# Last-group tail reworked: output projection split over two free PSUM banks, a second row buffer laid over `soft`, one combined scatter of both expert choices, reordered Pool tail

A Trainium2 kernel in raw Bass, reviewed for correctness before it was run.

## The reference

~~~python
import numpy as np
import jax
import jax.numpy as jnp
def _softmax(x, axis=-1):
    return jax.nn.softmax(x, axis=axis)
def _gelu(x):
    return jax.nn.gelu(x, approximate=True)
def _silu(x):
    return jax.nn.silu(x)
def _sigmoid(x):
    return jax.nn.sigmoid(x)
def _layernorm(x, axis=-1, eps=1e-05):
    m = jnp.mean(x, axis=axis, keepdims=True)
    v = jnp.var(x, axis=axis, keepdims=True)
    return (x - m) / jnp.sqrt(v + eps)
def _scatter_add(tgt, idx, src, axis=0):
    return tgt.at[idx].add(src)
def _segment_sum(src, seg, n):
    return jax.ops.segment_sum(src, seg, n)
kernel_name = 'mk_audio_tower_d1_tok_audfeat1024_r4_a3ce44'
def setup_inputs(seed: int=0):
    np.random.seed(seed)
    _w = jnp.asarray
    def _rec_inputs():
        import jax
        import jax.numpy as jnp
        _rk = jax.random.key(seed)
        x = -0.000520686 + 1.00062 * jax.random.normal(jax.random.fold_in(_rk, 1), (64, 2, 4096), jnp.float32)
        return x
    x = _rec_inputs()
    def _L0_tok_setup():
        import jax, jax.numpy as jnp
        import numpy as np
        DS_RATE = 16
        key = jax.random.key(seed)
        ks = jax.random.split(key, 5)
        B, Cin, L = (64, 2, 4096)
        C_mid = 32
        embed_dim = 128
        X = jax.random.normal(ks[0], (B, Cin, L), dtype=jnp.float32)
        W_embed = jax.random.normal(ks[1], (C_mid, Cin, 7), dtype=jnp.float32) * 0.1
        b_embed = jax.random.normal(ks[2], (C_mid,), dtype=jnp.float32) * 0.1
        W_proj = jax.random.normal(ks[3], (embed_dim, C_mid * DS_RATE, 1), dtype=jnp.float32) * 0.05
        b_proj = jax.random.normal(ks[4], (embed_dim,), dtype=jnp.float32) * 0.05
        return {'X': X, 'W_embed': W_embed, 'b_embed': b_embed, 'W_proj': W_proj, 'b_proj': b_proj}
    _L0_tok_all = _L0_tok_setup()
    _L0_tok_in = {k: v for k, v in _L0_tok_all.items() if k in ('W_embed', 'b_embed', 'W_proj', 'b_proj')}
    del _L0_tok_all
    def _L0_attn_setup():
        import jax, jax.numpy as jnp
        import numpy as np
        BATCH, SEQ = (2, 512)
        D_MODEL, D_STATE, D_CONV, EXPAND = (256, 16, 4, 2)
        D_INNER = EXPAND * D_MODEL
        def _selective_scan(xc, delta, A, Bm, Cm):
            dA = jnp.exp(delta[..., None] * A)
            dBx = delta[..., None] * Bm[:, :, None, :] * xc[..., None]
            h0 = jnp.zeros((xc.shape[0], xc.shape[2], A.shape[1]), xc.dtype)
            def step(h, inp):
                dA_t, dBx_t, c_t = inp
                h = dA_t * h + dBx_t
                y = jnp.einsum('bdn,bn->bd', h, c_t)
                return (h, y)
            _, ys = jax.lax.scan(step, h0, (dA.swapaxes(0, 1), dBx.swapaxes(0, 1), Cm.swapaxes(0, 1)))
            return ys.swapaxes(0, 1)
        def _forward(x, W_in, conv_w, conv_b, W_xproj, w_dt, b_dt, A_log, D_param, W_out):
            xz = x @ W_in
            x_inner, z = jnp.split(xz, 2, axis=-1)
            xc = jax.lax.conv_general_dilated(x_inner.swapaxes(1, 2), conv_w, window_strides=(1,), padding=[(D_CONV - 1, 0)], dimension_numbers=('NCH', 'OIH', 'NCH'), feature_group_count=D_INNER) + conv_b[None, :, None]
            xc = jax.nn.silu(xc.swapaxes(1, 2))
            x_ssm = xc @ W_xproj
            delta_raw = x_ssm[..., :1]
            Bm = x_ssm[..., 1:1 + D_STATE]
            Cm = x_ssm[..., 1 + D_STATE:]
            delta = jax.nn.softplus(delta_raw * w_dt + b_dt)
            A = -jnp.exp(A_log)
            y = _selective_scan(xc, delta, A, Bm, Cm)
            y = y + xc * D_param
            y = y * jax.nn.silu(z)
            return y @ W_out
        key = jax.random.key(seed)
        ks = jax.random.split(key, 8)
        x = jax.random.normal(ks[0], (BATCH, SEQ, D_MODEL), jnp.float32)
        W_in = jax.random.normal(ks[1], (D_MODEL, 2 * D_INNER), jnp.float32) * D_MODEL ** (-0.5)
        conv_w = jax.random.normal(ks[2], (D_INNER, 1, D_CONV), jnp.float32) * D_CONV ** (-0.5)
        conv_b = jnp.zeros((D_INNER,), jnp.float32)
        W_xproj = jax.random.normal(ks[3], (D_INNER, 2 * D_STATE + 1), jnp.float32) * D_INNER ** (-0.5)
        w_dt = jax.random.normal(ks[4], (D_INNER,), jnp.float32)
        b_dt = jnp.zeros((D_INNER,), jnp.float32)
        A_log = jnp.log(jnp.tile(jnp.arange(1, D_STATE + 1, dtype=jnp.float32), (D_INNER, 1)))
        D_param = jnp.ones((D_INNER,), jnp.float32)
        W_out = jax.random.normal(ks[5], (D_INNER, D_MODEL), jnp.float32) * D_INNER ** (-0.5)
        return dict(x=x, W_in=W_in, conv_w=conv_w, conv_b=conv_b, W_xproj=W_xproj, w_dt=w_dt, b_dt=b_dt, A_log=A_log, D_param=D_param, W_out=W_out)
    _L0_attn_all = _L0_attn_setup()
    _L0_attn_in = {k: v for k, v in _L0_attn_all.items() if k in ('W_in', 'conv_w', 'conv_b', 'W_xproj', 'w_dt', 'b_dt', 'A_log', 'D_param', 'W_out')}
    del _L0_attn_all
    def _L0_ffn_setup():
        import jax, jax.numpy as jnp
        import numpy as np
        N_EXPERTS = 8
        TOP_K = 2
        key = jax.random.key(seed)
        ks = jax.random.split(key, 5)
        B, T, C, H, E = (4, 512, 256, 512, N_EXPERTS)
        scale = 0.02
        return {'x': jax.random.normal(ks[0], (B, T, C), dtype=jnp.float32), 'w_gate': jax.random.normal(ks[1], (C, E), dtype=jnp.float32) * scale, 'wi': jax.random.normal(ks[2], (E, C, H), dtype=jnp.float32) * scale, 'wg': jax.random.normal(ks[3], (E, C, H), dtype=jnp.float32) * scale, 'wo': jax.random.normal(ks[4], (E, H, C), dtype=jnp.float32) * scale}
    _L0_ffn_all = _L0_ffn_setup()
    _L0_ffn_in = {k: v for k, v in _L0_ffn_all.items() if k in ('w_gate', 'wi', 'wg', 'wo')}
    del _L0_ffn_all
    return {'x': x, 'L0_tok_W_embed': _L0_tok_in['W_embed'], 'L0_tok_b_embed': _L0_tok_in['b_embed'], 'L0_tok_W_proj': _L0_tok_in['W_proj'], 'L0_tok_b_proj': _L0_tok_in['b_proj'], 'L0_attn_W_in': _L0_attn_in['W_in'], 'L0_attn_conv_w': _L0_attn_in['conv_w'], 'L0_attn_conv_b': _L0_attn_in['conv_b'], 'L0_attn_W_xproj': _L0_attn_in['W_xproj'], 'L0_attn_w_dt': _L0_attn_in['w_dt'], 'L0_attn_b_dt': _L0_attn_in['b_dt'], 'L0_attn_A_log': _L0_attn_in['A_log'], 'L0_attn_D_param': _L0_attn_in['D_param'], 'L0_attn_W_out': _L0_attn_in['W_out'], 'L0_ffn_w_gate': _L0_ffn_in['w_gate'], 'L0_ffn_wi': _L0_ffn_in['wi'], 'L0_ffn_wg': _L0_ffn_in['wg'], 'L0_ffn_wo': _L0_ffn_in['wo']}
def reference(x, L0_tok_W_embed, L0_tok_b_embed, L0_tok_W_proj, L0_tok_b_proj, L0_attn_W_in, L0_attn_conv_w, L0_attn_conv_b, L0_attn_W_xproj, L0_attn_w_dt, L0_attn_b_dt, L0_attn_A_log, L0_attn_D_param, L0_attn_W_out, L0_ffn_w_gate, L0_ffn_wi, L0_ffn_wg, L0_ffn_wo):
    import jax
    import jax.numpy as jnp
    def _L0_tok_ref(X, W_embed, b_embed, W_proj, b_proj):
        import jax, jax.numpy as jnp
        import numpy as np
        DS_RATE = 16
        ds = DS_RATE
        h = jax.lax.conv_general_dilated(X, W_embed, window_strides=(1,), padding=((3, 3),), dimension_numbers=('NCH', 'OIH', 'NCH'))
        h = h + b_embed[None, :, None]
        B, C, L = h.shape
        Ld = L // ds
        h = h.reshape(B, C, Ld, ds).transpose(0, 3, 1, 2).reshape(B, ds * C, Ld)
        out = jnp.einsum('oc,bcl->bol', W_proj[:, :, 0], h) + b_proj[None, :, None]
        return out
    def _L0_attn_ref(x, W_in, conv_w, conv_b, W_xproj, w_dt, b_dt, A_log, D_param, W_out):
        import jax, jax.numpy as jnp
        import numpy as np
        BATCH, SEQ = (2, 512)
        D_MODEL, D_STATE, D_CONV, EXPAND = (256, 16, 4, 2)
        D_INNER = EXPAND * D_MODEL
        def _selective_scan(xc, delta, A, Bm, Cm):
            dA = jnp.exp(delta[..., None] * A)
            dBx = delta[..., None] * Bm[:, :, None, :] * xc[..., None]
            h0 = jnp.zeros((xc.shape[0], xc.shape[2], A.shape[1]), xc.dtype)
            def step(h, inp):
                dA_t, dBx_t, c_t = inp
                h = dA_t * h + dBx_t
                y = jnp.einsum('bdn,bn->bd', h, c_t)
                return (h, y)
            _, ys = jax.lax.scan(step, h0, (dA.swapaxes(0, 1), dBx.swapaxes(0, 1), Cm.swapaxes(0, 1)))
            return ys.swapaxes(0, 1)
        def _forward(x, W_in, conv_w, conv_b, W_xproj, w_dt, b_dt, A_log, D_param, W_out):
            xz = x @ W_in
            x_inner, z = jnp.split(xz, 2, axis=-1)
            xc = jax.lax.conv_general_dilated(x_inner.swapaxes(1, 2), conv_w, window_strides=(1,), padding=[(D_CONV - 1, 0)], dimension_numbers=('NCH', 'OIH', 'NCH'), feature_group_count=D_INNER) + conv_b[None, :, None]
            xc = jax.nn.silu(xc.swapaxes(1, 2))
            x_ssm = xc @ W_xproj
            delta_raw = x_ssm[..., :1]
            Bm = x_ssm[..., 1:1 + D_STATE]
            Cm = x_ssm[..., 1 + D_STATE:]
            delta = jax.nn.softplus(delta_raw * w_dt + b_dt)
            A = -jnp.exp(A_log)
            y = _selective_scan(xc, delta, A, Bm, Cm)
            y = y + xc * D_param
            y = y * jax.nn.silu(z)
            return y @ W_out
        return _forward(x, W_in, conv_w, conv_b, W_xproj, w_dt, b_dt, A_log, D_param, W_out)
    def _L0_ffn_ref(x, w_gate, wi, wg, wo):
        import jax, jax.numpy as jnp
        import numpy as np
        N_EXPERTS = 8
        TOP_K = 2
        B, T, C = x.shape
        E = w_gate.shape[-1]
        logits = jnp.einsum('btc,ce->bte', x, w_gate)
        gates = jax.nn.softmax(logits, axis=-1)
        topk_vals, topk_idx = jax.lax.top_k(gates, TOP_K)
        onehot = jax.nn.one_hot(topk_idx, E, dtype=x.dtype)
        combine = jnp.einsum('btk,btke->bte', topk_vals, onehot)
        x_flat = x.reshape(B * T, C)
        combine_flat = combine.reshape(B * T, E)
        out = jnp.zeros_like(x_flat)
        for e in range(E):
            up = x_flat @ wi[e]
            gate = x_flat @ wg[e]
            y = jax.nn.silu(gate) * up @ wo[e]
            out = out + combine_flat[:, e:e + 1] * y
        return out.reshape(B, T, C)
    h = _L0_tok_ref(x, L0_tok_W_embed, L0_tok_b_embed, L0_tok_W_proj, L0_tok_b_proj)
    h = h + _L0_attn_ref(_layernorm(h, axis=-1), L0_attn_W_in, L0_attn_conv_w, L0_attn_conv_b, L0_attn_W_xproj, L0_attn_w_dt, L0_attn_b_dt, L0_attn_A_log, L0_attn_D_param, L0_attn_W_out)
    h = h + _L0_ffn_ref(_layernorm(h, axis=-1), L0_ffn_w_gate, L0_ffn_wi, L0_ffn_wg, L0_ffn_wo)
    return h
_drawn_inputs = setup_inputs
def setup_inputs(seed=0):
    import zlib
    import numpy as np
    out = dict(_drawn_inputs(seed))
    spreads = {'L0_attn_conv_b': (0.0, 0.1), 'L0_attn_b_dt': (0.0, 0.1), 'L0_attn_D_param': (1.0, 0.2)}
    factors = {'L0_ffn_w_gate': 8.0,
     'L0_ffn_wi': 7.259,
     'L0_ffn_wg': 7.345,
     'L0_ffn_wo': 7.248,
     'L0_tok_b_embed': 4.922,
     'L0_tok_b_proj': 8.0}
    for name, (base, spread) in spreads.items():
        noise = np.random.default_rng([zlib.crc32(name.encode()), seed]).standard_normal(out[name].shape)
        drawn = base * np.exp(spread * noise) if base else spread * noise
        out[name] = jnp.asarray(drawn.astype(out[name].dtype))
    for name, factor in factors.items():
        out[name] = (out[name] * factor).astype(out[name].dtype)
    return out
~~~

## The kernel before

This version passed the check below.

Parts that the change does not touch are left out, as marked.

~~~python
from contextlib import ExitStack
import concourse.bass as bass
from concourse import mybir
ALU = mybir.AluOpType
ACT = mybir.ActivationFunctionType
AX_X = mybir.AxisListType.X
F32 = mybir.dt.float32
BF16 = mybir.dt.bfloat16
I32 = mybir.dt.int32
U32 = mybir.dt.uint32
P = 128
def audio_tower(nc, x, W_embed, b_embed, W_proj, b_proj, W_in, conv_w, conv_b, W_xproj, w_dt, b_dt, A_log,
                D_param, W_out, w_gate, wi, wg, wo, out):
    B, CI, L = x.shape
    CM, _, KW = W_embed.shape
    PAD = KW // 2
    T = W_proj.shape[0]
    DS = W_proj.shape[1] // CM
    C = L // DS
    WIN = DS + KW - 1
    KX = CI * WIN + 1
    DI = W_out.shape[0]
    NCH = DI // P
    NK = C // P
    S = A_log.shape[1]
    TAPS = conv_w.shape[2]
    R = 2 * S + 1
    E = w_gate.shape[1]
    H = wi.shape[2]
    NH = H // P
    GB = 4
    GT = GB * T
    G = B // GB
    NJ = DS * CM // P
    SPC = P // CM
    EPS = 1e-5
    ROW = C + 2
    TOKENS = B * T
    REG = TOKENS + P
    NT = -(-(2 * TOKENS // P + E - 1) // 4) * 4
    MW = 2 * NK * H + NH * C
    QN = 4
    NQ = S // QN
    UN = NCH * NQ
    HU = 2 * UN
    HC = HU // NCH
    assert T == P and GT == 512 and C == 256 and NCH == 4 and G % 2 == 0 and S == 16 and H == 512
    rows_dram = nc.dram_tensor("expert_rows", [E * REG + P, ROW], F32).ap()
    ssm_dram = nc.dram_tensor("ssm_rows", [G, R, GT], F32).ap()
    h_dram = nc.dram_tensor("h_saved_rows", [G, P, GB * C], F32).ap()
    with ExitStack() as ctx:
        def sb(name, shape, dt=F32):
            return ctx.enter_context(nc.sbuf_tensor(name, shape, dt))
        def sem(name):
            return ctx.enter_context(nc.semaphore(name))
# ... lines 56 to 78 left out
        SCN = NCH * GT
        arena = sb("arena", [P, E * MW])
        xc = [arena[:, i * SCN:(i + 1) * SCN].rearrange("p (c t) -> p c t", c=NCH) for i in range(2)]
        B_AT, C_AT, X_AT = 2 * SCN, 2 * SCN + S * GT, 2 * SCN + 2 * S * GT
# ... lines 83 to 93 left out
        XI = T + TAPS - 1
# ... lines 95 to 105 left out
        xn2t = xn[:, :, :].rearrange("p (k b) c -> p k (b c)", k=NK)
        stat = sb("stat", [P, 2, GB, 6])
        mv = sb("mv", [P, 2, GB, 2])
        veps = sb("veps", [P, 2, GB])
        rstd = sb("rstd", [P, 2, GB])
        negm = sb("negm", [P, 2, GB])
        shift = sb("shift", [P, 2, GB])
        lmax = sb("lmax", [P, GB])
        esum = sb("esum", [P, GB])
        einv = sb("einv", [P, GB])
        second = sb("second", [P, GB])
        esecond = sb("esecond", [P, GB])
        kmax = sb("kmax", [P, GB])
        oh = sb("oh", [P, 2, GB, E], BF16)
        slot = sb("slot", [P, 2, GB], U32)
        band = z[:, 0, 0:NJ * KX].rearrange("p (j k) -> p j k", j=NJ)
        e_last = z[0:1, 1, 0:KX]
        bp_row = z[0:1, 2, 0:T]
        wp_sb = z[:, 3, :]
        wpt = u[:, 0, :].rearrange("p (j t) -> p j t", j=NJ)
        ne = sb("ne", [1, E])
        ebase = sb("ebase", [P, E])
        jlim = sb("jlim", [1, TOKENS // P])
        tile_no = sb("tile_no", [1, NT])
        cmp1 = z[0:1, 0, 0:E * (TOKENS // P)].rearrange("p (e j) -> p e j", e=E)
        cmp2 = z[0:1, :, :].rearrange("p c t -> p (c t)")[:, 0:NT * E].rearrange("p (i e) -> p i e", e=E)
        cmp3 = u[0:1, :, :].rearrange("p c t -> p (c t)")[:, 0:NT * E].rearrange("p (i e) -> p i e", e=E)
        nt = sb("nt", [1, E])
        ones_e = sb("ones_e", [1, E])
        tend = sb("tend", [1, E])
        e_of, t_of, r_of, b_of = (hnew[0:1, i, 0:NT] for i in range(4))
# ... lines 137 to 139 left out
        XB = 4
# ... lines 141 to 148 left out
        psum = ctx.enter_context(nc.psum_tensor("psum", [P, 8, 512], F32))
# ... lines 150 to 153 left out
        ON_POOL = {13: hnew, 16: hres, 18: hnew, 21: xn, 23: h2, 26: xn}
        DONE_WITH = {16: 13, 19: 16, 22: 18, 23: 21, 26: 23, 29: 26}
        OWN = [k for k in range(HU) if k not in ON_POOL]
        NOWN, NPL = len(OWN), len(ON_POOL)
        nth_own = {k: i for i, k in enumerate(OWN)}
        nth_pool = {k: i for i, k in enumerate(ON_POOL)}
        SUMS = [k for at in range(HU) for k in (at, DONE_WITH.get(at)) if k in nth_own and k == at or k != at and k in ON_POOL]
        nth_sum = {k: i for i, k in enumerate(SUMS)}
        LAST_SUM = [max(nth_sum[k] for k in range(HC * c, HC * c + HC)) for c in range(NCH)]
# ... lines 163 to 237 left out
        o_full = sem("o_full")
        h2_ready = sem("h2_ready")
        h2_stored = sem("h2_stored")
        row_ready = sem("row_ready")
        t_full = sem("t_full")
        xn2t_ready = sem("xn2t_ready")
        l_full = sem("l_full")
        lsub_ready = sem("lsub_ready")
        lexp_ready = sem("lexp_ready")
        second_exp = sem("second_exp")
        mask_ready = sem("mask_ready")
        n_full = sem("n_full")
        slot_ready = sem("slot_ready")
        scattered = sem("scattered")
        second_set = sem("second_set")
        first_set = sem("first_set")
        tok_step = sem("tok_step")
        dv = sem("dv")
        padded = sem("padded")
        w_loaded = sem("w_loaded")
        tab_ready = sem("tab_ready")
        pad_ready = sem("pad_ready")
        tile_loaded = [sem(f"tile_loaded{i}") for i in range(XB)]
        xg_turned = sem("xg_turned")
        xgt_ready = sem("xgt_ready")
        meta_ready = sem("meta_ready")
        gate_full = sem("gate_full")
        up_full = sem("up_full")
        silu_ready = sem("silu_ready")
        act_ready = sem("act_ready")
        at_full = sem("at_full")
# ... lines 269 to 272 left out
        N_EMB = 2 + DS + SPC
        N_PAR = 6
        N_WTS = 3
        N_DIAG = NCH * (TAPS + 1)
        X_PER = 16 * 4 * GB
        ROUTER = 15
# ... lines 279 to 286 left out
        def load_windows(eng, g, batches):
            for b in batches:
                def win(first_row, rows_, cut, width):
                    at0 = first_row * DS - PAD + cut
                    src = x[bass.ds(g * GB + b, 1), :, at0:at0 + width]
# ... lines 292 to 302 left out
        def _(sp):
# ... lines 304 to 306 left out
            for s in range(DS):
                j, q = s // SPC, s % SPC
                dst = band[q * CM:(q + 1) * CM, j, 0:CI * WIN].rearrange("p (c w) -> p c w", c=CI)[:, :, s:s + KW]
                sp.dma_start(dst, W_embed).then_inc(s_emb, 16)
            for q in range(SPC):
                sp.dma_start(band[q * CM:(q + 1) * CM, :, KX - 1:KX],
# ... lines 313 to 415 left out
        def _(pool):
# ... lines 417 to 466 left out
            def make_dbx(g, k):
# ... lines 468 to 473 left out
                if g == 0 and k == 0:
                    two = u[:, 0, :].rearrange("p (a t) -> p a t", a=1).broadcast_to([P, 2, GT])
                    pool.tensor_tensor(dBx[0][:, 0:2, :], two, b_rep[:, 0:2, :], ALU.mult).then_inc(dbx_first, 1)
                    pool.tensor_tensor(dBx[0][:, 2:4, :], two, b_rep[:, 2:4, :], ALU.mult).then_inc(dbx_ready, 1)
                    return
                rep = u[:, c, :].rearrange("p (a t) -> p a t", a=1).broadcast_to([P, QN, GT])
                pool.tensor_tensor(dBx[k % 2], rep, b_rep[:, q * QN:(q + 1) * QN, :], ALU.mult).then_inc(dbx_ready, 1)
            def first_row(g):
                pool.wait_ge(slot_ready, g + 1)
                pool.wait_ge(row_ready, g + 1)
                pool.tensor_copy(row[:, :, C:C + 1].bitcast(I32), tokf[:, :].rearrange("p (b a) -> p b a", a=1))\
                    .then_inc(tok_step, 1)
# ... lines 486 to 488 left out
                pool.tensor_scalar(tokf[:, :], tokf[:, :], float(GT), 1.0, ALU.add, ALU.mult)
            def second_row(g):
                pool.wait_ge(scattered, 16 * (2 * GB * g + GB))
                pool.wait_ge(second_exp, g + 1)
                pool.tensor_tensor(row[:, :, C + 1:C + 2], einv[:, :].rearrange("p (b a) -> p b a", a=1),
                                   esecond[:, :].rearrange("p (b a) -> p b a", a=1), ALU.mult).then_inc(second_set, 1)
            def times_c(g, k):
                pool.wait_ge(scan_done, HU * g + k + 1)
# ... lines 497 to 499 left out
                state = ON_POOL[k][:, :, :].rearrange("p b c -> p (b c)")
                pool.tensor_tensor(state, state, flat(c_rep[:, 2 * j:2 * j + 2, :]), ALU.mult).then_inc(hc_pool, 1)
            def scatter(g, k, b0):
                if b0 == 0:
                    pool.wait_ge((first_set, second_set)[k], g + 1)
                for b in (b0, b0 + 1):
                    pool.indirect_dma_start(
                        out=rows_dram[:, :], out_offset=bass.IndirectOffsetOnAxis(ap=slot[:, k, b:b + 1], axis=0),
                        in_=row[:, b, :], in_offset=None).then_inc(scattered, 16)
            def step(g, par, first, second, more, last):
                add_delta(g, 0)
# ... lines 511 to 517 left out
                        add_delta(g, c)
                        make_u(g, par, c)
                    if not second:
                        if k == 1:
                            first_row(g - 2)
                        if k in (1, 2):
                            scatter(g - 2, 0, 2 * (k - 1))
                        if k == 4:
                            second_row(g - 2)
                        if k in (4, 5):
                            scatter(g - 2, 1, 2 * (k - 4))
                    if k == 7 and not first:
                        rsqrt(g - 1, 1, stat2, pow2)
                    if k in (8, 9, 10, 12, 13, 14):
                        times_c(g, {8: 13, 9: 16, 10: 18, 12: 21, 13: 23, 14: 26}[k])
            def scatter_group(g):
                first_row(g)
                scatter(g, 0, 0)
                scatter(g, 0, 2)
                second_row(g)
                scatter(g, 1, 0)
                scatter(g, 1, 2)
            def tail(g):
                scatter_group(g - 1)
                rsqrt(g, 1, stat2, pow2)
                scatter_group(g)
            pool.wait_ge(s_const, 9)
            rsqrt(0, 0, stat1, pow1)
            steps(step, tail)
            pool.wait_ge(h2_stored, 16 * G)
            def add_tile(i, k, first):
                pool.wait_ge(y_ready, i + 1)
                if not first:
                    pool.wait_ge(added, 16 * i)
                pool.sem_inc(passed, 1)
                pool.indirect_dma_start(
                    out=out.rearrange("b o l -> (b o) l"),
                    out_offset=bass.IndirectOffsetOnAxis(ap=tok_id[k][:, 0:1], axis=0), in_=yt[k % 2],
                    in_offset=None, bounds_check=TOKENS - 1, oob_is_err=False, compute_op=ALU.add).then_inc(added, 16)
            for k in range(XB):
                add_tile(k, k, k == 0)
# ... lines 559 to 562 left out
        def _(actq):
            actq.wait_ge(s_zero, 1)
            load_windows(actq, 0, (0, 1))
            actq.wait_ge(s_wpt, 1)
            actq.activation(wpt.rearrange("p j t -> p (j t)"), bank_a, ACT.Copy).then_inc(s_wptc, 1)
            actq.wait_ge(s_weff, 1)
            actq.activation(w_eff[:, :], bank_b[0:KX, 0:T], ACT.Copy).then_inc(s_weffc, 1)
            def evac_xt(g, m):
                actq.wait_ge(tx_full, 2 * g + m + 1)
                if m == 0:
                    ahead(actq, h2_ready, 2 * (g - 2))
                    ahead(actq, sum_done, HU * (g - 2) + nth_sum[16] + 1)
                nc.scalar.activation(xt[m], bank_a[0:KX, :], ACT.Copy).then_inc(tx_free, 1)
            def evac_h(g, m):
                actq.wait_ge(emb_full, 2 * g + m + 1)
# ... lines 578 to 580 left out
                dst = hnew[:, 2 * m:2 * m + 2, :].rearrange("p b c -> p (b c)")
                nc.scalar.activation(dst, bank_a, ACT.Copy).then_inc(emb_free, 1)
            def norm1(g, part):
                if part == 0:
# ... lines 585 to 593 left out
            def evac_xnt(g, k):
                actq.wait_ge(xnt_full, NK * g + k + 1)
                nc.scalar.activation(xnt[:, k, :], bank_a, ACT.Copy).then_inc(xnt_free, 1)
            def evac_xi(g, c, bank=bank_a):
                actq.wait_ge(xi_full, NCH * g + c + 1)
                ahead(actq, conv_full, NCH * g + c - 1)
                nc.scalar.activation(xi[c % 2][:, :, TAPS - 1:XI], bank.rearrange("p (b t) -> p b t", b=GB), ACT.Copy)\
                    .then_inc(xi_done, 1)
            def evac_conv(g, par, c, bank=bank_a):
                actq.wait_ge(conv_full, NCH * g + c + 1)
                if c == 0:
# ... lines 605 to 638 left out
            def evac_ssm(g):
                actq.wait_ge(ssm_full, g + 1)
                ahead(actq, ssm_stored, 16 * g)
                nc.scalar.activation(ssm_sb[:, :], bank_a[0:R, :], ACT.Copy).then_inc(ssm_done, 1)
            def softplus_abs(g, c):
                if c == 0:
# ... lines 645 to 648 left out
            def softplus_exp(g):
                actq.wait_ge(abs_ready, NCH * (g + 1) - 1)
                nc.scalar.activation(soft[:, :, :], soft[:, :, :], ACT.Exp, scale=-1.0).then_inc(sexp_ready, 1)
            def softplus_ln(g):
                actq.wait_ge(sexp_ready, g + 1)
                nc.scalar.activation(soft[:, :, :], soft[:, :, :], ACT.Ln, bias=1.0).then_inc(ln_ready, 1)
            def softplus_relu(g, c):
                ahead(actq, u_ready, NCH * (g - 1) + c + 1)
# ... lines 657 to 659 left out
            def evac_z(g, c):
                actq.wait_ge(z_full, NCH * g + c + 1)
                ahead(actq, gate_done, NCH * (g - 1) + c + 1)
                nc.scalar.activation(z[:, c, :], bank_a, ACT.Copy).then_inc(z_free, 1)
            def silu_z(g):
                actq.wait_ge(z_free, NCH * (g + 1))
                nc.scalar.activation(z[:, :, :], z[:, :, :], ACT.Silu).then_inc(z_ready, 1)
            def exps(g, k):
                c, j = k // HC, k % HC
                if j == 0:
                    actq.wait_ge(delta_ready, NCH * g + c + 1)
                if k >= 2 and k - 2 in ON_POOL:
                    actq.wait_ge(scan_done, HU * g + k - 1)
# ... lines 673 to 683 left out
                    last = nc.scalar.activation(o, d, ACT.Exp, scale=a_neg[:, c, n:n + 1])
                last.then_inc(dA_ready, 1)
            def norm2(g, part):
                if part == 0:
                    actq.wait_ge(pow2, g + 1)
                    ahead(actq, scattered, 16 * 2 * GB * g)
                for b in (2 * part, 2 * part + 1):
                    last = nc.scalar.activation(row[:, b, 0:C], h2[:, b, :], ACT.Identity, scale=rstd[:, 1, b:b + 1],
                                                bias=shift[:, 1, b:b + 1])
                if part == 1:
                    last.then_inc(row_ready, 1)
            def evac_xn2t(g, k):
                actq.wait_ge(t_full, NK * g + k + 1)
                actq.wait_ge(sum_done, HU * g + nth_sum[26] + 1)
                nc.scalar.activation(xn2t[:, k, :], bank_b, ACT.Copy).then_inc(xn2t_ready, 1)
            def router_exp(g):
                actq.wait_ge(lsub_ready, g + 1)
                nc.scalar.activation(r_ex, r_sub, ACT.Exp).then_inc(lexp_ready, 1)
            def second_gate(g):
                actq.wait_ge(dv, ROUTER * g + 7)
                ahead(actq, second_set, g)
                nc.scalar.activation(esecond[:, :], second[:, :], ACT.Exp).then_inc(second_exp, 1)
            def front():
                for m in range(2):
                    evac_xt(0, m)
                for m in range(2):
                    evac_h(0, m)
                actq.wait_ge(s_par, 16 * N_PAR)
                actq.activation(a_neg[:, :, :], a_neg[:, :, :], ACT.Exp).then_inc(s_aexp, 1)
                norm1(0, 0)
                norm1(0, 1)
# ... lines 715 to 769 left out
                            evac_xt(g + 2, k - 22)
                        if k in (24, 25):
                            evac_h(g + 2, k - 24)
                    if not last:
                        if k in (23, 24, 25, 26):
                            softplus_abs(g + 1, k - 23)
                        if k == 27:
                            softplus_exp(g + 1)
                        if k == 28:
                            softplus_ln(g + 1)
                        if k in (26, 29, 30):
                            softplus_relu(g + 1, (26, 29, 30).index(k))
                        if k in (29, 30, 31):
                            evac_z(g + 1, k - 29)
            def tail(g):
                norm2(g, 0)
                norm2(g, 1)
                evac_xn2t(g, 0)
                evac_xn2t(g, 1)
                router_exp(g)
                second_gate(g)
            actq.wait_ge(s_zero, 2)
            front()
            actq.wait_ge(s_diag, N_DIAG + 1)
            exps(0, 0)
            softplus_exp_rest()
            evac_z(0, 1)
            steps(step, tail)
            def evac_x(i, k):
                actq.wait_ge(xg_turned, i + 1)
                if not (isinstance(i, int) and i < 2):
                    actq.wait_ge(up_full, i - 1)
                nc.scalar.activation(xgt[k % 2], px[:, 0:C], ACT.Copy).then_inc(xgt_ready, 1)
            def silu(i, k):
                actq.wait_ge(gate_full, i + 1)
                if not (isinstance(i, int) and i < 2):
                    actq.wait_ge(act_ready, i - 1)
                nc.scalar.activation(sg[k % 2], pg[k % 2], ACT.Silu).then_inc(silu_ready, 1)
            def weigh(i, k):
                actq.wait_ge(y_full, i + 1)
                actq.wait_ge(meta_ready, i + 1)
                if not (isinstance(i, int) and i < 2):
                    actq.wait_ge(added, 16 * (i - 1))
                nc.scalar.activation(yt[k % 2], py[k % 2], ACT.Copy, scale=tok_w[k][:, 0:1]).then_inc(y_ready, 1)
            def tiles(i, first, last):
                for k in range(XB):
# ... lines 816 to 827 left out
        def _(dve):
# ... lines 829 to 840 left out
            dve.wait_ge(s_band0, 4)
            dve.memset(pad_row[:, C:C + 1].bitcast(I32), TOKENS).then_inc(s_set, 1)
            def stats(which, src):
                for b in range(GB):
                    ins = nc.vector.bn_stats(stat[:, which, b, :], src[:, b, :])
# ... lines 846 to 855 left out
            def stats2(g):
                dve.wait_ge(h2_ready, 2 * g + 2)
                ahead(dve, pow2, g)
                stats(1, h2)
            def scan(g, k):
# ... lines 861 to 870 left out
                else:
                    out_ = h
                nc.vector.tensor_tensor_scan(out_, h, src, 0.0, ALU.mult, ALU.add).then_inc(scan_done, 1)
            def state_free(g, k):
                if k == 13:
                    dve.wait_ge(xn_ready, min(g + 2, G))
                    dve.wait_ge(h_saved, 16 * min(g + 2, G))
                if k == 16:
                    if g == 0:
                        dve.wait_ge(emb_free, 4)
                    else:
                        dve.wait_ge(h2_ready, 2 * g)
                if k == 18:
                    dve.wait_ge(sum_done, HU * g + nth_sum[13] + 1)
# ... lines 885 to 892 left out
            def times_c(g, k):
# ... lines 894 to 896 left out
                dve.wait_ge(scan_done, HU * g + k + 1)
                if k < HC and (k % 2 == 0 or k - 1 in ON_POOL):
                    dve.wait_ge(c_loaded[k // 2], 16 * (g + 1))
                if n >= 2:
                    dve.wait_ge(sum_done, HU * g + nth_sum[OWN[n - 2]] + 1)
                else:
                    ahead(dve, sum_done, HU * (g - 1) + nth_sum[OWN[NOWN + n - 2]] + 1)
                nc.vector.tensor_tensor(flat(hc[n % 2][:, :, :]), flat(dA[k % 2]), flat(c_rep[:, 2 * j:2 * j + 2, :]),
                                        ALU.mult).then_inc(hc_ready, 1)
            def gate_y(g, c):
                dve.wait_ge(sum_done, HU * g + LAST_SUM[c] + 1)
                if c == 0:
                    dve.wait_ge(z_ready, g + 1)
                    ahead(dve, o_full, 2 * g)
                nc.vector.tensor_tensor(yz[:, c, :], yacc[c % 2], z[:, c, :], ALU.mult).then_inc(gate_done, 1)
            def residual(g, m):
                dve.wait_ge(o_full, 2 * g + m + 1)
                if m == 0:
                    dve.wait_ge(hres_loaded, 16 * (g + 1))
                    ahead(dve, h2_stored, 16 * g)
                    ahead(dve, row_ready, g)
                dst = h2[:, 2 * m:2 * m + 2, :].rearrange("p b c -> p (b c)")
                src = hres[:, 2 * m:2 * m + 2, :].rearrange("p b c -> p (b c)")
                nc.vector.tensor_tensor(dst, bank_b, src, ALU.add).then_inc(h2_ready, 1)
            def after(g, k):
                dve.wait_ge(dv, ROUTER * g + k)
            def bc(ap):
                return ap.rearrange("p (b a) -> p b a", a=1).broadcast_to([P, GB, E])
            def router_max(g):
                dve.wait_ge(l_full, g + 1)
                logits = bank_b[:, 0:GB * E].rearrange("p (b e) -> p b e", b=GB)
                nc.vector.tensor_reduce(lmax[:, :], logits, AX_X, ALU.max).then_inc(dv, 1)
            def router_sub(g):
                after(g, 1)
                logits = bank_b[:, 0:GB * E].rearrange("p (b e) -> p b e", b=GB)
                nc.vector.tensor_tensor(r_sub, logits, bc(lmax[:, :]), ALU.subtract).then_inc(lsub_ready, 1)
            def first_keys(g):
                dve.wait_ge(lexp_ready, g + 1)
                nc.vector.scalar_tensor_tensor(out=r_key, in0=r_sub, scalar=0.0, in1=key_w[:, :, :],
                                               op0=ALU.is_ge, op1=ALU.mult).then_inc(dv, 1)
            def largest_key(g, n):
                after(g, n)
# ... lines 939 to 942 left out
            def without_first(g):
                after(g, 4)
                nc.vector.scalar_tensor_tensor(out=r_rest, in0=oh[:, 0, :, :], scalar=-1.0e30, in1=r_sub,
                                               op0=ALU.mult, op1=ALU.add).then_inc(dv, 1)
            def exp_sum(g):
                nc.vector.tensor_reduce(esum[:, :], r_ex, AX_X, ALU.add).then_inc(dv, 1)
            def second_max(g):
                after(g, 5)
                ahead(dve, second_exp, g)
                nc.vector.tensor_reduce(second[:, :], r_rest, AX_X, ALU.max).then_inc(dv, 1)
            def exp_inverse(g):
                after(g, 6)
                ahead(dve, second_set, g)
                nc.vector.reciprocal(einv[:, :], esum[:, :]).then_inc(dv, 1)
            def second_equal(g):
                after(g, 7)
                nc.vector.tensor_tensor(r_eq, r_rest, bc(second[:, :]), ALU.is_equal).then_inc(dv, 1)
            def second_keys(g):
                after(g, 9)
                nc.vector.tensor_tensor(r_key, r_eq, key_w[:, :, :], ALU.mult).then_inc(dv, 1)
            def positions(g):
                dve.wait_ge(n_full, g + 1)
                earlier = bank_b[:, 0:GB * E].rearrange("p (b e) -> p b e", b=GB)
                cb_ = counts[:, :].rearrange("p (a e) -> p a e", a=1).broadcast_to([P, GB, E])
                nc.vector.tensor_tensor(r_pos, earlier, cb_, ALU.add).then_inc(dv, 1)
            def new_counts(g):
                after(g, 12)
# ... lines 970 to 976 left out
            def slots(g):
                after(g, 14)
                nc.vector.tensor_reduce(r_slot, r_at, AX_X, ALU.add).then_inc(dv, 1)
            def slots_out(g):
                after(g, 15)
                nc.vector.tensor_copy(slot[:, :, :], r_slot).then_inc(slot_ready, 1)
            def front():
# ... lines 984 to 994 left out
                for c in range(NCH):
                    dve.tensor_scalar(diag_d[:, c, :], ident[:, :], dpar[:, c:c + 1], None, ALU.mult).then_inc(s_diag, 1)
                dve.wait_ge(s_diag, N_DIAG + 1)
                stats1(1)
# ... lines 999 to 1041 left out
                            without_first(g - 1)
                            exp_sum(g - 1)
                        if k == 24:
                            second_equal(g - 1)
                        if k == 25:
                            largest_key(g - 1, 10)
                        if k == 28:
                            new_counts(g - 1)
                            chosen_positions(g - 1)
                        if k == 29:
                            slots_out(g - 1)
                    if k == 29 and more:
                        stats1(g + 2)
            def tail(g):
                gate_y(g, NCH - 1)
                residual(g, 0)
                residual(g, 1)
                stats2(g)
                aggregate(g, 1, stat2)
                router_max(g)
                router_sub(g)
                first_keys(g)
                largest_key(g, 2)
                one_hot(g, 3, 0, dv)
                without_first(g)
                exp_sum(g)
                second_max(g)
                exp_inverse(g)
                second_equal(g)
                second_keys(g)
                largest_key(g, 10)
                one_hot(g, 11, 1, mask_ready)
# ... lines 1074 to 1080 left out
            base = ROUTER * G
            dve.wait_ge(slot_ready, G)
            nc.vector.tensor_copy(pad_at[:, :], counts[0:1, :]).then_inc(pad_ready, 1)
            nc.vector.tensor_tensor(ne[:, :], counts[0:1, :], ebase[0:1, :], ALU.subtract).then_inc(dv, 1)
            dve.wait_ge(dv, base + 1)
            J = TOKENS // P
# ... lines 1087 to 1089 left out
            dve.wait_ge(dv, base + 2)
            nc.vector.tensor_reduce(nt[:, :], cmp1, AX_X, ALU.add).then_inc(dv, 1)
            dve.wait_ge(dv, base + 3)
            nc.vector.tensor_tensor_scan(tend[:, :], ones_e[:, :], nt[:, :], 0.0, ALU.mult, ALU.add).then_inc(dv, 1)
            dve.wait_ge(dv, base + 4)
            te_b = tend[:, :].rearrange("p (a e) -> p a e", a=1).broadcast_to([1, NT, E])
# ... lines 1096 to 1098 left out
            dve.wait_ge(dv, base + 5)
            nc.vector.tensor_reduce(e_of, cmp2, AX_X, ALU.add).then_inc(dv, 1)
            nc.vector.tensor_tensor(cmp3, cmp2, nt_b, ALU.mult).then_inc(dv, 1)
            dve.wait_ge(dv, base + 7)
            nc.vector.tensor_reduce(t_of, cmp3, AX_X, ALU.add).then_inc(dv, 1)
            dve.wait_ge(dv, base + 8)
            nc.vector.tensor_tensor(r_of, tile_no[:, :], t_of, ALU.subtract).then_inc(dv, 1)
            nc.vector.tensor_scalar(b_of, e_of, float(REG), None, ALU.mult).then_inc(dv, 1)
            dve.wait_ge(dv, base + 10)
            nc.vector.scalar_tensor_tensor(out=r_of, in0=r_of, scalar=float(P), in1=b_of,
                                           op0=ALU.mult, op1=ALU.add).then_inc(dv, 1)
            dve.wait_ge(dv, base + 11)
            nc.vector.tensor_scalar(tab[:, 1, 0:NT], r_of, float(E * REG), None, ALU.min).then_inc(dv, 1)
            nc.vector.tensor_scalar(tab[:, 0, 0:NT], e_of, float(E - 1), None, ALU.min).then_inc(dv, 1)
            dve.wait_ge(dv, base + 13)
            dve.sem_inc(tab_ready, 1)
            def meta(i, k):
                dve.wait_ge(tile_loaded[k], (16 * (i // XB + 1)) if isinstance(i, int) else (i - k) * (16 // XB) + 16)
                if not (isinstance(i, int) and i < XB):
                    dve.wait_ge(added, 16 * (i - XB + 1))
# ... lines 1119 to 1143 left out
        def _(pe):
# ... lines 1145 to 1191 left out
            def project_x_first(c):
# ... lines 1193 to 1196 left out
                project(c, emb_pair[c % 2]).then_inc(xi_full, 1)
            def conv(g, c, part, bank=bank_a):
                if part == 0:
                    pe.wait_ge(xi_done, NCH * g + c + 1)
# ... lines 1201 to 1223 left out
            def project_z(g, c, embedded):
# ... lines 1225 to 1227 left out
                else:
                    pe.wait_ge(z_free, NCH * g + c)
                project(NCH + c).then_inc(z_full, 1)
            def skip(g, par, c):
                ahead(pe, gate_done, NCH * g + c - 1)
                nc.tensor.matmul(yacc[c % 2], diag_d[:, c, :], xc[par][:, c, :], start=True, stop=False).then_inc(skip_done, 1)
            def add_state(g, k):
                if k in ON_POOL:
# ... lines 1236 to 1242 left out
                    last = nc.tensor.matmul(yacc[c % 2], ident[:, :], state[:, i, :], start=False,
                                            stop=(nth_sum[k] == LAST_SUM[c] and i == 1))
                last.then_inc(sum_done, 1)
            def project_out(g, m, b):
                if m == 0 and b == 0:
                    pe.wait_ge(gate_done, NCH * (g + 1))
                    ahead(pe, slot_ready, g)
                if m == 1 and b == 0:
                    pe.wait_ge(h2_ready, 2 * g + 1)
                t0 = (2 * m + b) * T
                for c in range(NCH):
                    last = nc.tensor.matmul(bank_b[:, b * C:(b + 1) * C], yz[:, c, t0:t0 + T], w_out_sb[:, c, :],
                                            start=(c == 0), stop=(c == NCH - 1))
                if b == 1:
                    last.then_inc(o_full, 1)
            def turn_row(g, k):
                if k == 0:
                    pe.wait_ge(row_ready, g + 1)
                    pe.wait_ge(h2_ready, 2 * g + 2)
                else:
                    pe.wait_ge(xn2t_ready, NK * g + k)
                for b in range(GB):
                    last = nc.tensor.transpose(bank_b[:, b * T:(b + 1) * T], row[:, b, k * P:(k + 1) * P],
                                               ident[:, :])
                last.then_inc(t_full, 1)
            def router(g):
                pe.wait_ge(xn2t_ready, NK * (g + 1))
                for b in range(GB):
                    for k in range(NK):
                        last = nc.tensor.matmul(bank_b[:, b * E:(b + 1) * E], xn2t[:, k, b * T:(b + 1) * T],
                                                w_gate_sb[:, k, :], start=(k == 0), stop=(k == NK - 1))
                last.then_inc(l_full, 1)
            def count(g):
                pe.wait_ge(lsub_ready, g + 1)
                pe.wait_ge(mask_ready, g + 1)
                for b in range(GB + 1):
                    dst = bank_b[:, b * E:(b + 1) * E]
                    parts = [(below, oh[:, k, b, :]) for k in range(2) if b < GB]
# ... lines 1281 to 1309 left out
            def step(g, par, first, second, more, last):
                for k in range(HU):
# ... lines 1312 to 1325 left out
                            x_ssm(g + 1, 1 - par)
                        if k in (29, 30, 31):
                            project_z(g + 1, k - 29, 2 * min(g + 3, G))
                    if not first:
                        if k in (17, 18):
                            turn_row(g - 1, k - 17)
                        if k == 19:
                            router(g - 1)
                        if k == 27:
                            count(g - 1)
                    if more:
                        if k in (22, 23):
                            turn_x(g + 2, k - 22)
                        if k in (24, 25):
                            embed(g + 2, k - 24)
                    if k % HC == 0:
                        skip(g, par, k // HC)
                    if k not in ON_POOL:
                        add_state(g, k)
                    if k in DONE_WITH:
                        add_state(g, DONE_WITH[k])
            def tail(g):
                for m in range(2):
                    for b in range(2):
                        project_out(g, m, b)
                turn_row(g, 0)
                turn_row(g, 1)
                router(g)
                count(g)
            front()
            pe.wait_ge(s_diag, N_DIAG + 1)
            steps(step, tail)
            pe.wait_ge(tab_ready, 1)
            pe.wait_ge(w_loaded, 16 * 3 * E)
            def turn_tile(i, k):
                pe.wait_ge(tile_loaded[k], (16 * (i // XB + 1)) if isinstance(i, int) else (i - k) * (16 // XB) + 16)
                if not (isinstance(i, int) and i < 1):
                    pe.wait_ge(xgt_ready, i)
                for q in range(NK):
                    last = nc.tensor.transpose(px[:, q * P:(q + 1) * P], xg[k][:, q * P:(q + 1) * P], ident[:, :])
                last.then_inc(xg_turned, 1)
            def hidden(i, k, e, base, dst, done):
                for q in range(NK):
                    w = w_moe[:, bass.ds(e, 1), base + q * H:base + (q + 1) * H].rearrange("p a h -> p (a h)")
# ... lines 1370 to 1416 left out
_INS = ['x', 'L0_tok_W_embed', 'L0_tok_b_embed', 'L0_tok_W_proj', 'L0_tok_b_proj', 'L0_attn_W_in', 'L0_attn_conv_w',
        'L0_attn_conv_b', 'L0_attn_W_xproj', 'L0_attn_w_dt', 'L0_attn_b_dt', 'L0_attn_A_log', 'L0_attn_D_param',
        'L0_attn_W_out', 'L0_ffn_w_gate', 'L0_ffn_wi', 'L0_ffn_wg', 'L0_ffn_wo']
_OUT = (64, 128, 256)
def kernel(**inputs):
# ... lines 1422 to 1427 left out
    for name in _INS:
        a = _np.ascontiguousarray(inputs[name])
        arrays[f"in_{name}_dram"] = a
        args.append(nc.dram_tensor(f"in_{name}_dram", a.shape, _mybir.dt.from_np(a.dtype), kind="ExternalInput").ap())
    args.append(nc.dram_tensor("out_0_dram", _OUT, _mybir.dt.from_np(_np.dtype("float32")), kind="ExternalOutput").ap())
# ... lines 1433 to 1436 left out
~~~

## The change

The change shortens the serial tail after the last group. Three of the four chunks of the output projection are issued inside the last step, into `bank_a` and `yacc[0]`, so only the fourth chunk remains for the tail. The normalised rows of the last group go to `row2`, laid over the idle `soft` buffer, so the norm need not wait for the previous group's scatters, and the Pool computes the norm's `rsqrt` before it finishes those scatters. First-choice rows leave from `row2` and second-choice rows from a copy in `row`, so all eight scatters can be issued together.

~~~diff
--- before.py
+++ after.py
@@ -117,8 +117,9 @@
         esecond = sb("esecond", [P, GB])
         kmax = sb("kmax", [P, GB])
         oh = sb("oh", [P, 2, GB, E], BF16)
         slot = sb("slot", [P, 2, GB], U32)
+        row2 = soft[:, :, :].rearrange("p c t -> p (c t)")[:, 0:GB * ROW].rearrange("p (b c) -> p b c", b=GB)
         band = z[:, 0, 0:NJ * KX].rearrange("p (j k) -> p j k", j=NJ)
         e_last = z[0:1, 1, 0:KX]
         bp_row = z[0:1, 2, 0:T]
         wp_sb = z[:, 3, :]
@@ -249,8 +250,10 @@
         n_full = sem("n_full")
         slot_ready = sem("slot_ready")
         scattered = sem("scattered")
         second_set = sem("second_set")
+        row_copied = sem("row_copied")
+        last_set = sem("last_set")
         first_set = sem("first_set")
         tok_step = sem("tok_step")
         dv = sem("dv")
         padded = sem("padded")
@@ -529,19 +532,37 @@
                     if k == 7 and not first:
                         rsqrt(g - 1, 1, stat2, pow2)
                     if k in (8, 9, 10, 12, 13, 14):
                         times_c(g, {8: 13, 9: 16, 10: 18, 12: 21, 13: 23, 14: 26}[k])
-            def scatter_group(g):
-                first_row(g)
-                scatter(g, 0, 0)
-                scatter(g, 0, 2)
-                second_row(g)
-                scatter(g, 1, 0)
-                scatter(g, 1, 2)
+            def scatter_last(g):
+                pool.wait_ge(row_ready, g + 1)
+                pool.wait_ge(mask_ready, g + 1)
+                weight = einv[:, :].rearrange("p (b a) -> p b a", a=1)
+                pool.tensor_copy(row2[:, :, C:C + 1].bitcast(I32), tokf[:, :].rearrange("p (b a) -> p b a", a=1))\
+                    .then_inc(last_set, 1)
+                pool.tensor_copy(row2[:, :, C + 1:C + 2], weight).then_inc(last_set, 1)
+                pool.wait_ge(row_copied, 1)
+                pool.wait_ge(second_exp, g + 1)
+                pool.tensor_copy(row[:, :, C:C + 1].bitcast(I32), tokf[:, :].rearrange("p (b a) -> p b a", a=1))\
+                    .then_inc(last_set, 1)
+                pool.tensor_tensor(row[:, :, C + 1:C + 2], weight, esecond[:, :].rearrange("p (b a) -> p b a", a=1),
+                                   ALU.mult).then_inc(last_set, 1)
+                pool.wait_ge(last_set, 4)
+                pool.wait_ge(slot_ready, g + 1)
+                for k, src in ((0, row2), (1, row)):
+                    for b in range(GB):
+                        pool.indirect_dma_start(
+                            out=rows_dram[:, :], out_offset=bass.IndirectOffsetOnAxis(ap=slot[:, k, b:b + 1], axis=0),
+                            in_=src[:, b, :], in_offset=None).then_inc(scattered, 16)
             def tail(g):
-                scatter_group(g - 1)
+                first_row(g - 1)
+                scatter(g - 1, 0, 0)
+                scatter(g - 1, 0, 2)
                 rsqrt(g, 1, stat2, pow2)
-                scatter_group(g)
+                second_row(g - 1)
+                scatter(g - 1, 1, 0)
+                scatter(g - 1, 1, 2)
+                scatter_last(g)
             pool.wait_ge(s_const, 9)
             rsqrt(0, 0, stat1, pow1)
             steps(step, tail)
             pool.wait_ge(h2_stored, 16 * G)
@@ -695,8 +716,19 @@
             def evac_xn2t(g, k):
                 actq.wait_ge(t_full, NK * g + k + 1)
                 actq.wait_ge(sum_done, HU * g + nth_sum[26] + 1)
                 nc.scalar.activation(xn2t[:, k, :], bank_b, ACT.Copy).then_inc(xn2t_ready, 1)
+            def norm2_last(g):
+                actq.wait_ge(pow2, g + 1)
+                actq.wait_ge(delta_ready, NCH * (g + 1))
+                for b in range(GB):
+                    last = nc.scalar.activation(row2[:, b, 0:C], h2[:, b, :], ACT.Identity, scale=rstd[:, 1, b:b + 1],
+                                                bias=shift[:, 1, b:b + 1])
+                last.then_inc(row_ready, 1)
+            def copy_rows(g):
+                actq.wait_ge(row_ready, g + 1)
+                actq.wait_ge(scattered, 16 * 2 * GB * g)
+                nc.scalar.activation(row[:, :, 0:C], row2[:, :, 0:C], ACT.Copy).then_inc(row_copied, 1)
             def router_exp(g):
                 actq.wait_ge(lsub_ready, g + 1)
                 nc.scalar.activation(r_ex, r_sub, ACT.Exp).then_inc(lexp_ready, 1)
             def second_gate(g):
@@ -781,13 +813,13 @@
                             softplus_relu(g + 1, (26, 29, 30).index(k))
                         if k in (29, 30, 31):
                             evac_z(g + 1, k - 29)
             def tail(g):
-                norm2(g, 0)
-                norm2(g, 1)
+                norm2_last(g)
                 evac_xn2t(g, 0)
                 evac_xn2t(g, 1)
                 router_exp(g)
+                copy_rows(g)
                 second_gate(g)
             actq.wait_ge(s_zero, 2)
             front()
             actq.wait_ge(s_diag, N_DIAG + 1)
@@ -908,17 +940,17 @@
                 if c == 0:
                     dve.wait_ge(z_ready, g + 1)
                     ahead(dve, o_full, 2 * g)
                 nc.vector.tensor_tensor(yz[:, c, :], yacc[c % 2], z[:, c, :], ALU.mult).then_inc(gate_done, 1)
-            def residual(g, m):
+            def residual(g, m, bank=bank_b):
                 dve.wait_ge(o_full, 2 * g + m + 1)
                 if m == 0:
                     dve.wait_ge(hres_loaded, 16 * (g + 1))
                     ahead(dve, h2_stored, 16 * g)
                     ahead(dve, row_ready, g)
                 dst = h2[:, 2 * m:2 * m + 2, :].rearrange("p b c -> p (b c)")
                 src = hres[:, 2 * m:2 * m + 2, :].rearrange("p b c -> p (b c)")
-                nc.vector.tensor_tensor(dst, bank_b, src, ALU.add).then_inc(h2_ready, 1)
+                nc.vector.tensor_tensor(dst, bank, src, ALU.add).then_inc(h2_ready, 1)
             def after(g, k):
                 dve.wait_ge(dv, ROUTER * g + k)
             def bc(ap):
                 return ap.rearrange("p (b a) -> p b a", a=1).broadcast_to([P, GB, E])
@@ -1053,10 +1085,10 @@
                     if k == 29 and more:
                         stats1(g + 2)
             def tail(g):
                 gate_y(g, NCH - 1)
-                residual(g, 0)
-                residual(g, 1)
+                residual(g, 0, bank_a)
+                residual(g, 1, yacc[0])
                 stats2(g)
                 aggregate(g, 1, stat2)
                 router_max(g)
                 router_sub(g)
@@ -1254,16 +1286,30 @@
                     last = nc.tensor.matmul(bank_b[:, b * C:(b + 1) * C], yz[:, c, t0:t0 + T], w_out_sb[:, c, :],
                                             start=(c == 0), stop=(c == NCH - 1))
                 if b == 1:
                     last.then_inc(o_full, 1)
-            def turn_row(g, k):
+            def project_out_last(g, m, chunks):
+                bank = (bank_a, yacc[0])[m]
+                if chunks[0] == 0:
+                    pe.wait_ge(gate_done, NCH * g + len(chunks))
+                    pe.wait_ge(z_free, NCH * (g + 1))
+                else:
+                    pe.wait_ge(gate_done, NCH * (g + 1))
+                for b in range(2):
+                    t0 = (2 * m + b) * T
+                    for c in chunks:
+                        last = nc.tensor.matmul(bank[:, b * C:(b + 1) * C], yz[:, c, t0:t0 + T], w_out_sb[:, c, :],
+                                                start=(c == 0 and b == 0), stop=(c == NCH - 1 and b == 1))
+                if chunks[-1] == NCH - 1:
+                    last.then_inc(o_full, 1)
+            def turn_row(g, k, src=row):
                 if k == 0:
                     pe.wait_ge(row_ready, g + 1)
                     pe.wait_ge(h2_ready, 2 * g + 2)
                 else:
                     pe.wait_ge(xn2t_ready, NK * g + k)
                 for b in range(GB):
-                    last = nc.tensor.transpose(bank_b[:, b * T:(b + 1) * T], row[:, b, k * P:(k + 1) * P],
+                    last = nc.tensor.transpose(bank_b[:, b * T:(b + 1) * T], src[:, b, k * P:(k + 1) * P],
                                                ident[:, :])
                 last.then_inc(t_full, 1)
             def router(g):
                 pe.wait_ge(xn2t_ready, NK * (g + 1))
@@ -1337,20 +1383,22 @@
                         if k in (22, 23):
                             turn_x(g + 2, k - 22)
                         if k in (24, 25):
                             embed(g + 2, k - 24)
+                    if last and k in (30, 31):
+                        project_out_last(g, k - 30, (0, 1, 2))
                     if k % HC == 0:
                         skip(g, par, k // HC)
                     if k not in ON_POOL:
                         add_state(g, k)
                     if k in DONE_WITH:
                         add_state(g, DONE_WITH[k])
             def tail(g):
                 for m in range(2):
-                    for b in range(2):
-                        project_out(g, m, b)
-                turn_row(g, 0)
-                turn_row(g, 1)
+                    project_out_last(g, m, (NCH - 1,))
+                pe.wait_ge(slot_ready, g)
+                turn_row(g, 0, row2)
+                turn_row(g, 1, row2)
                 router(g)
                 count(g)
             front()
             pe.wait_ge(s_diag, N_DIAG + 1)
~~~

## The check

The check is the build for the chip, then a run in the instruction-level simulator with its race detector on. The run must end, and the outputs must be finite and agree with the reference within bounds. The ways it can end:

A. it passes
B. a data race: two accesses to the same memory (SBUF, PSUM or DRAM) that nothing orders, a PSUM bank conflict among them
C. a semaphore race: a wait that different increments can meet, or an increment or clear that is not ordered with a wait and can change what the wait sees
D. deadlock or hang: instructions wait on each other for ever, whether the build finds the cycle, the simulator stops, or the run times out
E. NaN or inf turns up in an output or on the way
F. wrong values: finite, but they differ from the reference by more than the check allows
G. a read of memory that was never written or still holds another tile's data, or an access out of bounds
H. the build refuses the kernel: no space, an operand or instruction that the hardware rules do not allow, or a check of the builder such as low-precision accumulation
I. the chip stops the program with an error

## The review, before the run

Here g = G-1 is the last group. A group has 8 scatters, so 128 counts of `scattered`.

**PSUM, projection.** `project_out_last(g, 0, (0,1,2))` writes `bank_a` after `z_free` reaches 4(g+1). That is the last evacuation of `bank_a` visible in the last step, because the next-group work is skipped. `yacc[0]` last held chunk 2, which `gate_y(g, 2)` reads; the wait `NCH * g + len(chunks)` is 4g+3, exactly that gate. Chunk 3 uses `yacc[1]`. Safe.

**Accumulation flags.** `start=(c == 0 and b == 0)` clears the written-bits of the whole 2 KiB bank on all four quadrants. The Trainium skill's "PSUM — Partial Sum Buffer" states this zero region. The first matmul for b=1 therefore overwrites, and chunk 3 later adds to both halves. A second start would have broken b=0. Safe.

**Deadlock.** PE stops at k=30 for `gate_y(g, 2)`, whose last sum (state 23) is added at k=26. DVE's `times_c` for k=31 needs the sum of `OWN[n-2]`, which is 29, already issued. Pool `rsqrt(g, 1, ...)` needs only `stat2`. `copy_rows` needs 128·g of `scattered`, all issued by Pool before `scatter_last`. No cycle found.

**`row2` over `soft`.** `softplus_abs` for the next group runs at k=23..26 while `exps` of chunk 3 still runs, so `soft` is not the delta that `exps` reads. Its reader is `add_delta`, and `delta_ready` at 4(g+1) covers it. Size is 4·258 = 1032 of 2048 columns. The dtype of `soft` is not shown and must be fp32. Pool writes columns C and C+1 while `copy_rows` may read 0:C; the bytes are disjoint.

**`row`.** `copy_rows` waits for the previous scatters and Pool waits for `row_copied`. Safe.

**`tokf`, `einv`, `esecond`.** The unsignalled `tokf` update precedes `second_row(g-1)`, whose `second_set` Pool waits on. `exp_inverse` and `second_gate` wait for `second_set` at g. Safe.

**Counts.** `last_set` gets 4 and is waited at 4. `row_ready` stays one per group, `o_full` two, `scattered` 128.

**`slot`: least trusted.** `slots_out(g)` overwrites all of `slot[:, :, :]` after only `after(g, 15)`. The indirect DMAs of group g-1 take their row numbers from `slot[:, k, b:b + 1]`. Nothing in `slots_out` waits for them.

Before the change the order was indirect. `norm2(g)` waited `ahead(actq, scattered, 16 * 2 * GB * g)`, and every later router step depended on its `row_ready`. In addition `rsqrt(g, 1, ...)` stood behind the whole of `scatter_group(g - 1)`, so even `pow2` followed the issue of those scatters.

`norm2_last` waits only for `pow2` and `delta_ready`, and `rsqrt` now precedes `second_row(g - 1)`. The remaining chain to `slots_out(g)` is `row_ready`, `t_full`, `xn2t_ready`, `l_full`, the router, `mask_ready`, `n_full`, `dv`.

Its one late link from Pool is `exp_inverse`, waiting for `second_set` at g. `second_row(g-1)` raises that after waiting for 16·(8(g-1)+4), so the k=0 scatters are finished. The four k=1 scatters are issued after that increment.

The wait for 128·g now sits in `copy_rows`. Its successors on ACT, `row_copied` and `second_exp` at g+1, are awaited only by Pool in the shown code. DVE never learns that `scatter(g-1, 1, ...)` has read `slot[:, 1, :]`.

This is a write after read across engines that no semaphore orders, whether the offsets count as read at issue or during the DMA. The router chain is long, so values would probably be right in time. A detector that follows ordering should still report it. A pass needs a wait in an omitted line, or a detector that ignores offset reads.

A 0.27, B 0.59, C 0.02, D 0.03, E 0.01, F 0.03, G 0.01, H 0.03, I 0.01

Forecast: B

## The result

The version failed with a data race.

~~~text
RaceCondition: Single-core race (core 0)
WRITE(slot) without proper synchronization with prior op READ(slot) that updates scattered to 1872, but this WRITE only waited on scattered >= 1856.
Prior Instruction I-3092 :  PL DMACopy out=[dt.float32@expert_rows_set:[[258, 66688], [1, 258]]] in=[dt.float32@row_set:[[1032, 128], [1, 258]], dt.uint32@slot_set+4:[[8, 128], [1, 1]], R[Pool_last_index_3090]] queue=qPoolDynamic mode=Copy oob_is_err=True cce_op=AluOpType.bypass single_packet=False ant_dge_precooked=False  update:S[scattered]+=16
Current Instruction I-11118 : DVE TensorCopy wait:S[dv]>=240 out=[dt.uint32@slot_set:[[8, 128], [1, 8]]] in=[dt.float32@psum_set+3392:[[4096, 128], [1, 8]]]  update:S[slot_ready]++1
~~~

## The repair

A later version passed the same check. Against the failing version:

~~~diff
--- before.py
+++ after.py
@@ -1101,18 +1101,19 @@
                 exp_inverse(g)
                 second_equal(g)
                 second_keys(g)
                 largest_key(g, 10)
                 one_hot(g, 11, 1, mask_ready)
                 positions(g)
                 new_counts(g)
                 chosen_positions(g)
                 slots(g)
+                dve.wait_ge(scattered, 16 * 2 * GB * g)
                 slots_out(g)
             front()
             steps(step, tail)
             base = ROUTER * G
             dve.wait_ge(slot_ready, G)
             nc.vector.tensor_copy(pad_at[:, :], counts[0:1, :]).then_inc(pad_ready, 1)
             nc.vector.tensor_tensor(ne[:, :], counts[0:1, :], ebase[0:1, :], ALU.subtract).then_inc(dv, 1)
             dve.wait_ge(dv, base + 1)
             J = TOKENS // P
~~~

## Why

**The fault.** In the last group, `slots_out` overwrites `slot` while the second-choice scatters of the group before may still be reading their row numbers from it. No semaphore on the Vector engine's path covers the end of those scatters.

**The numbers.** G is 64/4 = 16, so the last group is g = 15. Each group issues `2 * GB` = 8 scatters, each adding 16 to `scattered`, which makes 128 per group. Groups 0 to 14 therefore end at 1920.

The write in the message waits for `dv` >= 240. That is `after(g, 15)` with 15·15 + 15, so it is `slots_out(15)`. Its output is the whole of `slot[:, :, :]`.

The prior read uses `slot_set+4`, which is element 4 of each partition's row: `slot[:, 1, 0:1]`. It raises `scattered` to 1872, so it is the 117th scatter: 14·8 + 4 + 1. That is the first scatter of `scatter(g - 1, 1, 0)` in Pool's tail, belonging to group 14.

The value 1856 comes from `second_row(14)`, which waits for `16 * (2 * GB * g + GB)` = 16·116. It then raises `second_set` to 15, and `exp_inverse(15)` waits for that through `ahead(dve, second_set, g)`. The four second-choice scatters stand after this increment in Pool's code. The Vector engine thus inherits 1856 and nothing later, and the scatters that reach 1872, 1888, 1904 and 1920 are all uncovered. The tool names only the first.

**What the change removed.** Before it, `norm2(15, ...)` on the Scalar engine waited for `scattered` >= 16·2·4·15 = 1920 before raising `row_ready`. The transposes, the router and every Vector step from `router_max` down to `slots_out` hung on that signal. The wait was written to protect `row`, but it protected `slot` as well.

`norm2_last` writes `row2`, so it waits only for `pow2` and `delta_ready`. The 1920 wait moved to `copy_rows`, which stands after `router_exp` in the Scalar queue. What follows it, `row_copied` and `second_exp` at 16, is awaited in the printed code only by Pool in `scatter_last`. The Vector engine waits there for `second_exp` at 15 and no higher, in `second_max`.

Moving `rsqrt(g, 1, ...)` ahead of `second_row(g - 1)` also removed the order by which `pow2` followed the issue of those scatters. Keeping the old place would have given issue order only, not completion. The message is stated in values of `scattered`, so that alone would probably not have satisfied it (not run).

**The repair.** The single added line, `dve.wait_ge(scattered, 16 * 2 * GB * g)`, waits for 1920 directly before `slots_out(g)`. It is a true ordering of the write after all four reads, so it cures the fault.

The count cannot be met early. The next increments come from `scatter_last(15)`, which first waits for `slot_ready` at 16, raised by this very `slots_out`. No cycle arises either: the awaited scatters stand before `scatter_last` in Pool's code.

The split projection, `row2`, `last_set` and `copy_rows` are unchanged in the version that passed, so the check found no fault in them as they stand.

## On a chip

It could do harm: a late read of `slot[:, 1, b:b + 1]` would pick up group 15's row numbers and send group 14's second-choice rows to the wrong places in `rows_dram`. The Trainium skill's "Trainium Architecture — The Big Picture" says the engines run independently and that unsynchronised access to the same memory is a real hazard; the rest follows from the code. The router chain before `slots_out` is long, so the bad timing may be rare, and no chip run is shown.

## The review in hindsight

The review forecast B and named the exact pair: `slots_out(g)` against the second-choice scatters of group g-1 reading `slot`.

The deciding step was to ask what the dropped wait in `norm2` had been protecting besides `row`, and then to list what still led from Pool to `slots_out`. It found one late link: "`exp_inverse`, waiting for `second_set` at g. `second_row(g-1)` raises that after waiting for 16·(8(g-1)+4)". With g = 15 that is 1856, the figure in the tool's message.

It also followed the moved wait forward and saw that the successors of `copy_rows` "are awaited only by Pool in the shown code". That closed the one other path by which the Vector engine could have learned of 1920. The areas it called safe all stand unchanged in the version that passed.

## What to carry to other kernels

When a wait is moved or dropped because its buffer was replaced, list every other buffer that the same wait ordered through later signals; here a wait written for `row` was also the only wait shown that guarded `slot[:, 1, :]`. For each buffer that is rewritten, work out the largest count the writer is known to have seen and compare it with the count at which the last reader is sure to have finished, which for DMAs in flight together on one semaphore is the total of all of them. The offset tensor of an indirect DMA is a read like its data, and the race detector held it open until that DMA's own completion increment.
